# A change to a kernel

A Trainium2 kernel in raw Bass. Each change is traced through the code before it is run; then its result is given, and at the end why.

## The inputs

The reference program's inputs, by name, type and shape:

~~~text
L0_attn_x: float32 [4, 512, 256]
L0_attn_Wq: float32 [256, 256]
L0_attn_bq: float32 [256]
L0_attn_Wk: float32 [256, 256]
L0_attn_bk: float32 [256]
L0_attn_Wv: float32 [256, 256]
L0_attn_bv: float32 [256]
L0_attn_Wo: float32 [256, 256]
L0_attn_bo: float32 [256]
L0_ffn_ln_gamma: float32 [256]
L0_ffn_ln_beta: float32 [256]
L0_ffn_spline_bases: float32 [64, 4, 16]
L0_ffn_spline_slopes: float32 [64, 4, 16]
L0_ffn_output_scale: float32 [64]
~~~

## The kernel

This version passes the check below. Parts that the changes do not touch are left out, as marked.

~~~python
from contextlib import ExitStack
# ... lines 2 to 7 stand in the diff
ACT = mybir.ActivationFunctionType
AX = mybir.AxisListType
P = 128
NB, SEQ, F = 4, 512, 256
T = SEQ // P
NT = NB * T
KC = F // P
H, DH = 4, 64
UB = H * T
NU = NB * UB
NTILE, DS, GRID = 64, 4, 16
# ... lines 19 to 34 stand in the diff
X_STATS, X_NORM = (-16, -15), (-14, -13)
FILLING = ("ft", "o", "yt", "key", "oht", "ga")
POST = {"ft": 1, "o": 3, "stats": 5, "residual": 7, "x1_stats": 8, "yn": 10, "yt": 10, "key": 12,
# ... lines 38 to 44 stand in the diff
def post_slot(name, j):
    at = base_slot(j) + (POST if j < len(GROUPS) - N_LATE else LATE_POST)[name]
    return max(at, post_slot(name, j - 1)) if j else at
def all_fills():
    fills = [(UB * b + at, name, b) for b in range(NB) for name, at in (PREP if b else FIRST_PREP).items()]
    fills += [(post_slot(name, j), name, j) for j in range(len(GROUPS)) for name in FILLING]
    return sorted(fills, key=lambda f: f[0])
FILLS = all_fills()
ORDER = {(name, i): at for at, (_, name, i) in enumerate(FILLS)}
OTHERS = len(FILLS)
LAST_SLOT = post_slot("extremes", len(GROUPS) - 1)
def bank_of(name, i):
    return ORDER[name, i] % 2
def filled_count(name, i):
    return ORDER[name, i] // 2 + 1
def on_dve(g):
    return g % 4 == 3
def sandwich(nc, x, wq, bq, wk, bk, wv, bv, wo, bo, gamma, beta, bases, slopes, oscale, consts, out):
    with ExitStack() as ctx:
        def sb(name, shape, dt=F32):
            return ctx.enter_context(nc.sbuf_tensor(name, shape, dt))
        def sem(name):
            return ctx.enter_context(nc.semaphore(name))
        x_in = sb("x_in", [P, NT, F])
        x1 = sb("x1", [P, NT, F])
        xn = sb("xn", [P, T, F])
        xnT_hi, xnT_lo = sb("xnT_hi", [P, KC, SEQ], F32R), sb("xnT_lo", [P, KC, SEQ], F32R)
        W = {n: sb("w" + n, [P, KC, F]) for n in "qkvo"}
        W_hi = {n: sb(f"w{n}_hi", [P, KC, F], F32R) for n in "qkv"}
        W_lo = {n: sb(f"w{n}_lo", [P, KC, F], F32R) for n in "qkv"}
        bqk = sb("bqk", [P, 2, KC])
        bias_qk = sb("bias_qk", [P, 2, KC])
        bv_rows = sb("bv_rows", [P, F])
        bo_rows = sb("bo_rows", [P, F])
        gbT = sb("gbT", [P, 2, KC])
        cst = sb("cst", [P, CW])
        ident_b = sb("ident_b", [P, P], BF16)
        q_hi, q_lo = sb("q_hi", [P, 2, KC, SEQ], F32R), sb("q_lo", [P, 2, KC, SEQ], F32R)
        k_hi, k_lo = sb("k_hi", [P, 2, KC, SEQ], F32R), sb("k_lo", [P, 2, KC, SEQ], F32R)
# ... lines 84 to 88 left out
        feats = sb("feats", [P, GT, F])
        featsT = sb("featsT", [P, GT, KC, P])
        attn = sb("attn", [P, GT, F])
        yn = sb("yn", [P, GT, F])
        signT = sb("signT", [P, KC, GT * P], BF16)
        route = sb("route", [P, KC, NTILE], BF16)
        slp = sb("slp", [P, KC, GRID])
        ssum = sb("ssum", [P, KC])
        ssgn = sb("ssgn", [P, KC])
        keys = sb("keys", [P, GT, NTILE])
        kmax = sb("kmax", [P, GT])
        onehot = sb("onehot", [P, NT, NTILE], BF16)
        onehotT = sb("onehotT", [NTILE, NT, P], BF16)
        table = sb("table", [NTILE, TW])
        table_rest = sb("table_rest", [NTILE, TW])
        table_b = [sb(f"table_b{i}", [NTILE, TW], BF16) for i in range(3)]
        G = sb("G", [P, NT, TW])
        pick = sb("pick", [P, 2, GT, F])
        far = sb("far", [P, 2, GT, NTILE])
        nsl = sb("nsl", [P, NT, DS])
        xsl = sb("xsl", [P, NT, DS])
        tmn = sb("tmn", [P, 2, GT])
        acc = sb("acc", [P, 2, NTILE])
# ... lines 112 to 116 left out
        mva = sb("mva", [P, NT, 2])
        ra = sb("ra", [P, NT])
# ... lines 119 to 121 left out
        nm1 = sb("nm1", [P, NT])
        r1 = sb("r1", [P, NT])
        vy = sb("vy", [P, NT])
        sy = sb("sy", [P, NT])
        vt = [sb(f"vt{i}", [P, NT]) for i in range(5)]
        mhalf = sb("mhalf", [P, NT])
        phalf = sb("phalf", [P, NT])
        tmm = sb("tmm", [NTILE, 2])
        tmm_rest = sb("tmm_rest", [NTILE, 2])
        tmm_b = [sb(f"tmm_b{i}", [NTILE, 2], BF16) for i in range(3)]
# ... lines 132 to 148 stand in the diff
        put = sb("put", [P, NT, F])
        res = x_in
        psS = [ctx.enter_context(nc.psum_tensor(f"psS{i}", [P, SEQ], F32)) for i in range(NS)]
        psT = ctx.enter_context(nc.psum_tensor("psT", [P, SEQ], F32))
        psV = [ctx.enter_context(nc.psum_tensor(f"psV{i}", [P, SEQ], F32)) for i in range(2)]
        psX = [ctx.enter_context(nc.psum_tensor(f"psX{i}", [P, SEQ], F32)) for i in range(2)]
# ... lines 155 to 161 stand in the diff
        w_lo_ready = {n: sem(f"w{n}_lo_ready") for n in "qkv"}
        bqk_loaded, gbT_loaded, slp_loaded = sem("bqk_loaded"), sem("gbT_loaded"), sem("slp_loaded")
        bo_loaded, table_loaded, stored = sem("bo_loaded"), sem("table_loaded"), sem("stored")
        ones_set, ident_b_ready, table_ready = sem("ones_set"), sem("ident_b_ready"), sem("table_ready")
        bias_ready, ssum_ready, ssgn_ready, route_ready = (sem("bias_ready"), sem("ssum_ready"),
                                                           sem("ssgn_ready"), sem("route_ready"))
        x_stats, x_rstd, xn_ready = sem("x_stats"), sem("x_rstd"), sem("xn_ready")
        filled = [sem("filled0"), sem("filled1")]
        xnT_hi_ready, xnT_ready = sem("xnT_hi_ready"), sem("xnT_ready")
        qk_hi_ready, qk_ready, v_ready = sem("qk_hi_ready"), sem("qk_ready"), sem("v_ready")
        scores_ready, max_ready, probs_ready = sem("scores_ready"), sem("max_ready"), sem("probs_ready")
        turned, turned_act, turned_dve = sem("turned"), sem("turned_act"), sem("turned_dve")
# ... lines 174 to 183 left out
        scales_ready, var3_ready, r3_ready, c_ready = (sem("scales_ready"), sem("var3_ready"),
                                                       sem("r3_ready"), sem("c_ready"))
        rows_ready, put_ready, put_dve, res_ready = (sem("rows_ready"), sem("put_ready"), sem("put_dve"),
                                                     sem("res_ready"))
        dve_chain, pool_chain = sem("dve_chain"), sem("pool_chain")
# ... lines 189 to 193 left out
                    "ft": (featsT_ready, i + 1), "o": (o_copied, i + 1), "yt": (sign_ready, i + 1),
                    "key": (key_copied, i + 1), "oht": (onehotT_ready, i + 1), "ga": (gathered, i + 1)}[name]
        def run(attention, tasks, turned_weights=lambda s: None, evacuate_first=False):
            tasks = sorted(tasks, key=lambda task: task[:2])
            for s in range(min(0, tasks[0][0]), max(LAST_SLOT, NU + WEIGH) + 1):
                now = [task for task in tasks if task[0] == s]
                first = [task for task in now if evacuate_first and task[1] < OTHERS]
                for _, _, step, i in first:
# ... lines 202 to 212 stand in the diff
            return [(s, OTHERS, emit, i)]
        def post(name, emit):
            return [(post_slot(name, j), OTHERS, emit, j) for j in range(len(GROUPS))]
        class Chain:
            def __init__(self, eng, s):
                self.eng, self.s, self.n = eng, s, 0
            def __call__(self, ins):
                self.n += 1
                ins.then_inc(self.s, 1)
                self.eng.wait_ge(self.s, self.n)
        def spread(eng, n):
# ... lines 224 to 231 stand in the diff
            def load_x(b):
                sp.dma_start(x_in[:, T * b:T * b + T], x[b].rearrange("(p t) f -> p t f", t=T)).then_inc(x_loaded, 16)
            load_x(0)
            for n, w in (("q", wq), ("k", wk), ("v", wv)):
                sp.dma_start(W[n][:], w.rearrange("(c p) n -> p c n", p=P)).then_inc(w_loaded[n], 16)
            sp.dma_start(bv_rows[:], bv.unsqueeze(0).broadcast_to([P, F])).then_inc(bv_loaded, 16)
            sp.dma_start(slp[:], slopes.rearrange("(c n) j g -> (n j) c g", c=KC)).then_inc(slp_loaded, 16)
            sp.dma_start(W["o"][:], wo.rearrange("(c p) n -> p c n", p=P)).then_inc(w_loaded["o"], 16)
            sp.dma_start(bo_rows[:], bo.unsqueeze(0).broadcast_to([P, F])).then_inc(bo_loaded, 16)
            with nc.allow_non_contiguous_dma(reason="256 factors, one to a partition"):
                for i, v in enumerate((gamma, beta)):
                    sp.dma_start(gbT[:, i, :], v.rearrange("(c p) -> p c", p=P)).then_inc(gbT_loaded, 16)
            for dst, src in ((table[:, TG:TG + DS * GRID], bases.rearrange("n j g -> n (j g)")),
                             (table[:, TS:TS + DS * GRID], slopes.rearrange("n j g -> n (j g)")),
                             (table[:, TGA:TGA + 1], oscale.unsqueeze(1)),
# ... lines 247 to 252 left out
            for b in range(NB):
                for i in range(2):
                    sp.wait_ge(res_ready, 2 * b + i + 1)
                    sp.dma_start(out[b].rearrange("(p t) f -> p t f", t=T)[:, 2 * i:2 * i + 2],
                                 res[:, T * b + 2 * i:T * b + 2 * i + 2]).then_inc(stored, 16)
            sp.wait_ge(stored, 16 * 2 * NB)
        @block.gpsimd
        def _(pool):
            chain = Chain(pool, pool_chain)
            def x_scale(b):
                pool.wait_ge(x_stats, b + 1)
                chain(pool.tensor_scalar(vt[0][:, 0:T], mvx[:, :, 1], EPS, None, ALU.add))
                pool.tensor_tensor(rx[:], vt[0][:, 0:T], mhalf[:, 0:T], ALU.pow).then_inc(x_rstd, 1)
            def attn_scale(j):
                n, size = GROUPS[j]
                r = slice(n, n + size)
                pool.wait_ge(a_stats, j + 1)
                chain(pool.tensor_scalar(vt[1][:, r], mva[:, r, 1], EPS, None, ALU.add))
                pool.tensor_tensor(ra[:, r], vt[1][:, r], mhalf[:, r], ALU.pow).then_inc(a_rstd, 1)
            def yn_scale(j):
                n, size = GROUPS[j]
                r = slice(n, n + size)
                pool.wait_ge(x1_stats, j + 1)
                chain(pool.tensor_scalar(vt[2][:, r], mv1[:, r, 1], 1.0 + EPS, EPS * EPS, ALU.mult, ALU.add))
                chain(pool.tensor_tensor(r12[:, r], vt[2][:, r], mhalf[:, r], ALU.pow))
                chain(pool.tensor_scalar(nm1[:, r], mv1[:, r, 0], -1.0, None, ALU.mult))
                pool.tensor_tensor(nb12[:, r], nm1[:, r], r12[:, r], ALU.mult).then_inc(x1_scale, 1)
            def later_scales(j):
                n, size = GROUPS[j]
                r = slice(n, n + size)
                chain(pool.tensor_scalar(vt[3][:, r], mv1[:, r, 1], EPS, None, ALU.add))
                chain(pool.tensor_tensor(r1[:, r], vt[3][:, r], mhalf[:, r], ALU.pow))
# ... lines 285 to 290 stand in the diff
                pool.wait_ge(onehot_ready, j + 1)
                if j >= 2:
                    pool.wait_ge(nsl_ready, j - 1)
                for i in range(size):
                    ins = pool.tensor_tensor(pick[:, j % 2, i, :].rearrange("p (n j) -> p n j", j=DS),
                                             yn[:, i, :].rearrange("p (n j) -> p n j", j=DS),
                                             onehot[:, n + i, :].unsqueeze(2).broadcast_to([P, NTILE, DS]),
                                             ALU.mult)
# ... lines 299 to 302 left out
            def split_table(_):
                pool.wait_ge(table_loaded, 16 * 5)
                chain(pool.tensor_copy(table_b[0][:], table[:]))
                chain(pool.tensor_tensor(table_rest[:], table[:], table_b[0][:], ALU.subtract))
                chain(pool.tensor_copy(table_b[1][:], table_rest[:]))
                pool.tensor_tensor(table_b[2][:], table_rest[:], table_b[1][:],
                                   ALU.subtract).then_inc(table_ready, 1)
            tasks = at_slot(0, split_table)
            for b in range(NB):
                tasks += at_slot(UB * b + X_STATS[1], x_scale, b)
# ... lines 313 to 327 stand in the diff
                act.wait_ge(filled[bank_of(name, i)], filled_count(name, i))
                return psX[bank_of(name, i)]
            def xn_turned(c):
                def step(b):
                    ps = await_fill(f"xt{c}", b)
                    act.copy(xnT_hi[:, c, :], ps[:]).then_inc(xnT_hi_ready, 1)
                return step
            def projected(name, m):
# ... lines 336 to 341 left out
            def feats_turned(j):
                size = GROUPS[j][1]
                ps = await_fill("ft", j)
                act.copy(featsT[:, 0:size].rearrange("p t c q -> p (t c q)"),
                         ps[:, 0:size * F]).then_inc(featsT_ready, 1)
            def normalize_y(j):
                n, size = GROUPS[j]
# ... lines 349 to 355 left out
            def signs(j):
                size = GROUPS[j][1]
                ps = await_fill("yt", j)
                for c in range(KC):
# ... lines 360 to 362 left out
            def onehot_turned(j):
                n, size = GROUPS[j]
                ps = await_fill("oht", j)
                act.copy(onehotT[:, n:n + size, :].rearrange("q n p -> q (n p)"),
                         ps[0:NTILE, :].bitcast(BF16)[:, 0:size * P]).then_inc(onehotT_ready, 1)
            def rows_gathered(j):
                n, size = GROUPS[j]
                ps = await_fill("ga", j)
                act.copy(G[:, n:n + size, :].rearrange("p n w -> p (n w)"),
# ... lines 372 to 378 left out
            def copy_turned(g):
# ... lines 380 to 382 left out
                act.copy(probsT[:, g % 4, :], psT[:]).then_inc(turned_act, 1)
            def attention(s):
                if s < NU:
                    exp(s)
            def turned_weights(s):
                if 0 <= s - TURN < NU and not on_dve(s - TURN):
                    copy_turned(s - TURN)
            act.dma_start(cst[:], consts).then_inc(consts_loaded, 16)
            with nc.allow_non_contiguous_dma(reason="256 biases, one to a partition"):
                for i, v in enumerate((bq, bk)):
# ... lines 393 to 400 left out
            def slope_signs(_):
                act.wait_ge(ssum_ready, 1)
                act.activation(ssgn[:], ssum[:], ACT.Sign).then_inc(ssgn_ready, 1)
                act.wait_ge(gbT_loaded, 32)
            tasks = evacuate("xt0", xn_turned(0)) + evacuate("xt1", xn_turned(1))
            for m in range(KC):
                tasks += evacuate(f"q{m}", projected("q", m)) + evacuate(f"k{m}", projected("k", m))
            tasks += evacuate("ft", feats_turned) + post("yn", normalize_y) + evacuate("yt", signs)
# ... lines 409 to 415 stand in the diff
                                   scale=c1[:, n:n + 1]).then_inc(rows_ready, 1)
        @block.vector
        def _(dve):
            chain = Chain(dve, dve_chain)
            def await_fill(name, i):
                dve.wait_ge(filled[bank_of(name, i)], filled_count(name, i))
                return psX[bank_of(name, i)]
            def aggregate(mean_var, six, count, done):
# ... lines 424 to 426 left out
            def x_statistics(at):
                b, i = at
# ... lines 429 to 435 left out
            def x_norm(at):
                b, i = at
                dve.wait_ge(x_rstd, b + 1)
                for t in (2 * i, 2 * i + 1):
                    ins = dve.tensor_scalar(xn[:, t, :], x_in[:, T * b + t, :], mvx[:, t, 0:1],
                                            rx[:, t:t + 1], ALU.subtract, ALU.mult)
                ins.then_inc(xn_ready, 1)
            def xn_low(c):
                def step(b):
                    ps = await_fill(f"xt{c}", b)
                    dve.wait_ge(xnT_hi_ready, 2 * b + c + 1)
                    dve.tensor_tensor(xnT_lo[:, c, :], ps[:], xnT_hi[:, c, :], ALU.subtract).then_inc(xnT_ready, 1)
                return step
            def projected_low(name, m):
                def step(b):
# ... lines 451 to 453 left out
                    dve.scalar_tensor_tensor(out=lo[:, b % 2, m, :], in0=ps[:], scalar=bias_qk[:, i, m:m + 1],
                                             in1=hi[:, b % 2, m, :], op0=ALU.add,
                                             op1=ALU.subtract).then_inc(qk_ready, 1)
                return step
            def values(name, t0):
                def step(b):
                    ps = await_fill(name, b)
                    for t in (t0, t0 + 1):
                        ins = dve.tensor_tensor(
                            V[:, b % 2, t, :, 0:DH],
                            ps[:, (t - t0) * F:(t - t0 + 1) * F].rearrange("p (h d) -> p h d", h=H),
                            bv_rows[:].rearrange("p (h d) -> p h d", h=H), ALU.add)
                    ins.then_inc(v_ready, 1)
                return step
            def row_max(g):
                dve.wait_ge(scores_ready, g + 1)
                dve.tensor_reduce(nmax[:, g % 8:g % 8 + 1], psS[g % NS][:], AX.X, ALU.max,
                                  negate=True).then_inc(max_ready, 1)
            def copy_turned(g):
# ... lines 473 to 475 left out
                dve.tensor_copy(probsT[:, g % 4, :], psT[:]).then_inc(turned_dve, 1)
            def head_norm(n):
# ... lines 478 to 480 left out
                at = next(n - n0 for n0, size in GROUPS if n0 <= n < n0 + size)
                dve.tensor_tensor(feats[:, at, :].rearrange("p (h d) -> p h d", h=H), o[:, :, 0:DH],
                                  rsum[:, n % 2, :].unsqueeze(2).broadcast_to([P, H, DH]),
                                  ALU.mult).then_inc(feats_ready, 1)
            def attn_copy(j):
                size = GROUPS[j][1]
# ... lines 487 to 489 left out
                dve.tensor_tensor(attn[:, 0:size, :], ps[:, 0:size * F].rearrange("p (t f) -> p t f", t=size),
                                  bo_rows[:].unsqueeze(1).broadcast_to([P, size, F]),
                                  ALU.add).then_inc(o_copied, 1)
            def attn_statistics(j):
                n, size = GROUPS[j]
# ... lines 495 to 498 left out
                aggregate(lambda t: mva[:, n + t, :], st6a, size, a_stats)
            def residual(j):
                n, size = GROUPS[j]
                dve.wait_ge(a_rstd, j + 1)
                for i in range(size):
                    ins = dve.scalar_tensor_tensor(out=x1[:, n + i, :], in0=attn[:, i, :],
                                                   scalar=ra[:, n + i:n + i + 1], in1=x_in[:, n + i, :],
                                                   op0=ALU.mult, op1=ALU.add)
                ins.then_inc(x1_ready, 1)
            def x1_statistics(j):
                n, size = GROUPS[j]
# ... lines 510 to 514 left out
            def choose(j):
                n, size = GROUPS[j]
                ps = await_fill("key", j)
                ks = keys[:, 0:size, :]
                dve.tensor_tensor(ks, ps[:, 0:size * NTILE].rearrange("p (t n) -> p t n", t=size),
                                  tie.unsqueeze(1).broadcast_to([P, size, NTILE]), ALU.add).then_inc(key_copied, 1)
                dve.wait_ge(key_copied, j + 1)
                chain(dve.tensor_reduce(kmax[:, 0:size], ks, AX.X, ALU.max))
                dve.tensor_tensor(onehot[:, n:n + size, :], ks,
                                  kmax[:, 0:size].unsqueeze(2).broadcast_to([P, size, NTILE]),
                                  ALU.is_equal).then_inc(onehot_ready, 1)
                dve.wait_ge(onehot_ready, j + 1)
                dve.tensor_scalar(far[:, j % 2, 0:size, :], onehot[:, n:n + size, :], -2 * FAR, FAR, ALU.mult, ALU.add)
            def picked_features(j):
                n, size = GROUPS[j]
                dve.wait_ge(picked, j + 1)
                dve.tensor_reduce(nsl[:, n:n + size, :], pick[:, j % 2, 0:size, :].rearrange("p t (n j) -> p t j n", j=DS),
                                  AX.X, ALU.add).then_inc(nsl_ready, 1)
            def extremes(j):
                n, size = GROUPS[j]
                r = slice(n, n + size)
                dve.wait_ge(nsl_ready, j + 1)
                dve.wait_ge(gathered, j + 1)
                chain(dve.tensor_tensor(xsl[:, r, :], nsl[:, r, :], G[:, r, TBE:TBE + DS], ALU.mult))
                chain(dve.tensor_tensor(xsl[:, r, :], xsl[:, r, :], G[:, r, TBT:TBT + DS], ALU.add))
                dve.tensor_reduce(tmn[:, 0, 0:size], xsl[:, r, :], AX.X, ALU.min)
                chain(dve.tensor_reduce(tmn[:, 1, 0:size], xsl[:, r, :], AX.X, ALU.max, negate=True))
# ... lines 542 to 550 left out
            def attention(s):
                if s < NU:
                    row_max(s)
            def turned_weights(s):
                if 0 <= s - TURN < NU and on_dve(s - TURN):
                    copy_turned(s - TURN)
            def low_parts(_):
                for n, f in (("q", 0.5), ("k", 1.0), ("v", 1.0)):
                    dve.wait_ge(w_loaded[n], 16)
                    dve.wait_ge(w_hi_ready[n], 1)
                    dve.scalar_tensor_tensor(out=W_lo[n][:].rearrange("p c f -> p (c f)"),
                                             in0=W[n][:].rearrange("p c f -> p (c f)"), scalar=f,
                                             in1=W_hi[n][:].rearrange("p c f -> p (c f)"),
                                             op0=ALU.mult, op1=ALU.subtract).then_inc(w_lo_ready[n], 1)
                dve.wait_ge(bias_ready, 1)
                dve.wait_ge(bv_loaded, 16)
            def route_signs(_):
                dve.wait_ge(slp_loaded, 16)
                dve.tensor_reduce(ssum[:], slp[:], AX.X, ALU.add).then_inc(ssum_ready, 1)
# ... lines 570 to 572 left out
            def route_matrix(_):
                dve.wait_ge(ssgn_ready, 1)
                for c in range(KC):
                    ins = dve.tensor_scalar(route[:, c, :], rmask[:, c, :], ssgn[:, c:c + 1], None, ALU.mult)
# ... lines 577 to 579 left out
            for n in range(NT):
                tasks += at_slot(H * n + H + WEIGH, head_norm, n)
# ... lines 582 to 590 left out
            for m in range(KC):
                tasks += evacuate(f"q{m}", projected_low("q", m)) + evacuate(f"k{m}", projected_low("k", m))
            tasks += evacuate("va", values("va", 0)) + evacuate("vb", values("vb", 2))
            run(attention, tasks, turned_weights)
            dve.wait_ge(accT_ready, 1)
            chain(dve.tensor_reduce(tmm[:], psT[0:NTILE, 0:2 * P].rearrange("p (e n) -> p e n", e=2),
                                    AX.X, ALU.min))
            chain(dve.tensor_copy(tmm_b[0][:], tmm[:]))
            chain(dve.tensor_tensor(tmm_rest[:], tmm[:], tmm_b[0][:], ALU.subtract))
            chain(dve.tensor_copy(tmm_b[1][:], tmm_rest[:]))
            dve.tensor_tensor(tmm_b[2][:], tmm_rest[:], tmm_b[1][:], ALU.subtract).then_inc(tmm_ready, 1)
            dve.wait_ge(lohi_filled, 1)
            chain(dve.tensor_copy(lohi[:], psS[0][:, 0:2 * NT].rearrange("p (n e) -> p n e", e=2)))
            chain(dve.scalar_tensor_tensor(out=rden[:], in0=lohi[:, :, 1], scalar=-1.0,
                                           in1=lohi[:, :, 0], op0=ALU.mult, op1=ALU.subtract))
            chain(dve.tensor_scalar(rden[:], rden[:], 1e-8, None, ALU.add))
            dve.reciprocal(rden[:], rden[:])
            chain(dve.tensor_tensor(u16[:], xsl[:], lohi[:, :, 0].unsqueeze(2).broadcast_to([P, NT, DS]),
                                    ALU.subtract))
# ... lines 610 to 680 stand in the diff
                def step(i):
                    at = ORDER[name, i]
                    if at >= 2:
                        pe.wait_ge(*copied_out(FILLS[at - 2][1], FILLS[at - 2][2]))
                    pe.wait_ge(*source(i))
                    emit(psX[at % 2], i).then_inc(filled[at % 2], 1)
                return step
            def turn_xn(c):
# ... lines 689 to 693 left out
            def parts(out, a_hi, a_lo, b_hi, b_lo, first, last):
                pe.matmul(out, a_hi, b_lo, start=first, stop=False)
                pe.matmul(out, a_lo, b_hi, start=False, stop=False)
                return pe.matmul(out, a_hi, b_hi, start=False, stop=last)
            def project(name, m):
                cols = slice(m * P, (m + 1) * P)
                def emit(ps, b):
                    if b == 0 and m == 0:
                        pe.wait_ge(w_lo_ready[name], 1)
                    for c in range(KC):
                        ins = parts(ps[:], W_hi[name][:, c, cols], W_lo[name][:, c, cols],
                                    xnT_hi[:, c, :], xnT_lo[:, c, :], c == 0, c == KC - 1)
                    return ins
                return emit
            def project_v(t0):
                def emit(ps, b):
                    if b == 0 and t0 == 0:
                        pe.wait_ge(w_lo_ready["v"], 1)
                    for t in (t0, t0 + 1):
                        rows = slice(t * P, (t + 1) * P)
                        for c in range(KC):
                            ins = parts(ps[:, (t - t0) * F:(t - t0 + 1) * F], xnT_hi[:, c, rows],
                                        xnT_lo[:, c, rows], W_hi["v"][:, c, :], W_lo["v"][:, c, :],
                                        c == 0, c == KC - 1)
                    return ins
                return emit
            def turn_feats(ps, j):
                for i in range(GROUPS[j][1]):
                    for c in range(KC):
                        ins = pe.transpose(ps[:, i * F + c * P:i * F + (c + 1) * P],
                                           feats[:, i, c * P:(c + 1) * P], ident)
                return ins
            def project_o(ps, j):
                if j == 0:
                    pe.wait_ge(w_loaded["o"], 16)
                for i in range(GROUPS[j][1]):
                    for c in range(KC):
                        ins = pe.matmul(ps[:, i * F:(i + 1) * F], featsT[:, i, c, :], W["o"][:, c, :],
                                        start=(c == 0), stop=(c == KC - 1))
                return ins
            def turn_yn(ps, j):
                for c in range(KC):
                    for i in range(GROUPS[j][1]):
# ... lines 737 to 739 left out
            def key_sums(ps, j):
                if j == 0:
                    pe.wait_ge(route_ready, 1)
                for i in range(GROUPS[j][1]):
                    for c in range(KC):
                        ins = pe.matmul(ps[:, i * NTILE:(i + 1) * NTILE], signT[:, c, i * P:(i + 1) * P],
                                        route[:, c, :], start=(c == 0), stop=(c == KC - 1))
                return ins
            def turn_onehot(ps, j):
                n, size = GROUPS[j]
                if j == 0:
                    pe.wait_ge(ident_b_ready, 1)
                for i in range(size):
                    ins = pe.transpose(ps[0:NTILE, :].bitcast(BF16)[:, i * P:(i + 1) * P],
                                       onehot[:, n + i, :], ident_b[:])
                return ins
            def gather_rows(ps, j):
                n, size = GROUPS[j]
# ... lines 758 to 764 left out
            def scores(g):
                b, h, t = g // UB, g % H, g % UB // H
                if t == 0 and h % 2 == 0:
                    pe.wait_ge(qk_ready, 4 * b + h + 2)
                if g >= NS:
                    pe.wait_ge(probs_ready, g - NS + 1)
                rows = slice(DH * (h % 2), DH * (h % 2) + DH)
                m, qs = h // 2, slice(t * P, (t + 1) * P)
# ... lines 773 to 782 stand in the diff
                    copied(g - 1)
                for k in range(T):
                    ins = pe.transpose(psT[:, k * P:(k + 1) * P], probs[:, g % 4, k * P:(k + 1) * P], ident)
                ins.then_inc(turned, 1)
            def weighted(g):
                b, h, n = g // UB, g % H, g // H
                copied(g)
                if g % UB == 0:
                    pe.wait_ge(v_ready, 2 * b + 2)
                if h == 0 and n >= 2:
                    pe.wait_ge(feats_ready, n - 1)
                for k in range(T):
                    ins = pe.matmul(psV[n % 2][:, h * (DH + 1):(h + 1) * (DH + 1)],
                                    probsT[:, g % 4, k * P:(k + 1) * P], V[:, b % 2, k, h, :],
                                    start=(k == 0), stop=(k == T - 1))
                ins.then_inc(pv_done, 1)
# ... lines 799 to 808 stand in the diff
                return lambda j: (s, j + 1)
            steps = {
                "xt0": fill("xt0", turn_xn(0), by_batch(xn_ready, 2)),
                "xt1": fill("xt1", turn_xn(1), by_batch(xn_ready, 2)),
                "va": fill("va", project_v(0), by_batch(xnT_ready, 2)),
                "vb": fill("vb", project_v(2), by_batch(xnT_ready, 2)),
                "ft": fill("ft", turn_feats, lambda j: (feats_ready, sum(GROUPS[j]))),
                "o": fill("o", project_o, by_group(featsT_ready)),
                "yt": fill("yt", turn_yn, by_group(yn_ready)),
                "key": fill("key", key_sums, by_group(sign_ready)),
                "oht": fill("oht", turn_onehot, by_group(onehot_ready)),
                "ga": fill("ga", gather_rows, by_group(onehotT_ready)),
            }
            for m in range(KC):
                for name in "qk":
                    steps[f"{name}{m}"] = fill(f"{name}{m}", project(name, m), by_batch(xnT_ready, 2))
            pe.wait_ge(consts_loaded, 16)
# ... lines 826 to 832 stand in the diff
            ins.then_inc(accT_ready, 1)
            pe.wait_ge(tmm_ready, 1)
            for n in range(NT):
                for k in (2, 1, 0):
                    ins = pe.matmul(psS[0][:, 2 * n:2 * n + 2], onehotT[:, n, :], tmm_b[k][:],
                                    start=(k == 2), stop=(k == 0))
            ins.then_inc(lohi_filled, 1)
_INS = ["L0_attn_x", "L0_attn_Wq", "L0_attn_bq", "L0_attn_Wk", "L0_attn_bk", "L0_attn_Wv", "L0_attn_bv",
        "L0_attn_Wo", "L0_attn_bo", "L0_ffn_ln_gamma", "L0_ffn_ln_beta", "L0_ffn_spline_bases",
        "L0_ffn_spline_slopes", "L0_ffn_output_scale"]
def shape_constants(np):
    c = np.zeros((P, CW), np.float32)
    c[:, 0:P] = np.eye(P)
    feature = np.arange(KC)[None, :, None] * P + np.arange(P)[:, None, None]
    tile = np.arange(NTILE)[None, None, :]
    mask = (1024 * (feature // (F // NCL) == tile // (NTILE // NCL)) + 8 * (feature // DS == tile))
# ... lines 849 to 855 stand in the diff
    import concourse.bacc as _bacc
    from concourse.bass_utils import run_bass_kernel_spmd as _run
    nc = _bacc.Bacc("TRN2", target_bir_lowering=False, num_devices=1)
    arrays = {f"in_{n}": _np.ascontiguousarray(inputs[n]) for n in _INS}
    arrays["in_shape_constants"] = shape_constants(_np)
    args = [nc.dram_tensor(n, a.shape, mybir.dt.from_np(a.dtype), kind="ExternalInput").ap()
            for n, a in arrays.items()]
    args.append(nc.dram_tensor("out_dram", (NB, SEQ, F), F32, kind="ExternalOutput").ap())
# ... lines 864 to 866 left out
~~~

## The check

Each version is built for the chip and then run in the instruction-level simulator with its race detector on. The run must end, and the outputs must be finite and agree with the reference within bounds. A version can fail by a data race, a semaphore race, a deadlock, NaN or inf, wrong values, a read of memory that it has not written, or a refusal by the build. The simulator fills memory that was never written with NaN and refuses most reads of bytes that still belong to an earlier tile.

## Change 1, to the kernel above

~~~diff
--- before.py
+++ after.py
@@ -2,6 +2,7 @@
 import concourse.bass as bass
 from concourse import mybir
 F32 = mybir.dt.float32
+I32 = mybir.dt.int32
 F32R = mybir.dt.float32r
 BF16 = mybir.dt.bfloat16
 ALU = mybir.AluOpType
@@ -19,16 +20,20 @@
 NCL = 8
 EPS = 1e-5
 FAR = 1e38
-MAGIC = 1.5 * 2.0 ** 23
 TW = 2 * DS * GRID + 1 + 2 * DS
 TG, TS, TGA, TBE = 0, DS * GRID, 2 * DS * GRID, 2 * DS * GRID + 1
 TBT = TBE + DS
-CW = P + KC * NTILE + NTILE + GRID
+CW = P + KC * NTILE + NTILE
 GROUPS = [(n, 2) for n in range(0, NT - 2, 2)] + [(NT - 2, 1), (NT - 1, 1)]
 GT = 2
-CHUNKS = [(0, NT // 2), (NT // 2, NT // 2)]
+HALVES = [(0, NT // 2), (NT // 2, NT // 2)]
+BY_POOL = 6
 WARM_UP = 30
-TURN, WEIGH = 3, 4
+WHEN = (0, 2, 1)
+TURN = 3
+PE_ORDER = "wt"
+PE_ORDER2 = ""
+WEIGH = 5
 NS = 3
 PREP = {"xt0": -12, "xt1": -11, "q0": -10, "k0": -8, "q1": -7, "k1": -5, "va": -4, "vb": -3}
 FIRST_PREP = {"xt0": -12, "xt1": -11, "q0": -10, "k0": -9, "q1": -8, "k1": 0, "va": 1, "vb": 2}
@@ -38,7 +43,7 @@
         "oht": 14, "ga": 15, "picked": 15, "later": 16, "extremes": 17}
 LATE_POST = {"ft": 1, "o": 2, "stats": 3, "residual": 4, "x1_stats": 4, "yn": 4, "yt": 4, "key": 5,
              "oht": 6, "ga": 7, "picked": 7, "later": 8, "extremes": 8}
-N_LATE = 3
+N_LATE = 0
 def base_slot(j):
     n, size = GROUPS[j]
     return (n + size) * H - 1 + WEIGH
@@ -132,17 +137,14 @@
         lohi = sb("lohi", [P, NT, 2])
         rden = sb("rden", [P, NT])
         u16 = sb("u16", [P, NT, DS])
-        gi = sb("gi", [P, NT, DS])
-        over = sb("over", [P, NT, DS])
-        xloc = sb("xloc", [P, NT, DS])
-        piece = sb("piece", [P, NT * DS // 2, GRID])
-        hit = sb("hit", [P, NT // 2, 2 * DS, GRID])
-        coef = sb("coef", [P, NT, 2 * DS])
+        bit = sb("bit", [P, 2, NT, DS])
         delta = sb("delta", [P, NT, DS])
         sq = sb("sq", [P, NT, DS])
         s1 = sb("s1", [P, NT])
         s2 = sb("s2", [P, NT])
         r3 = sb("r3", [P, NT])
+        ym = sb("ym", [P, NT])
+        shift = sb("shift", [P, NT])
         c1 = sb("c1", [P, NT])
         c0 = sb("c0", [P, NT])
         rows_b = sb("rows_b", [P, NT, F])
@@ -155,7 +157,6 @@
         ident = cst[:, 0:P]
         rmask = cst[:, P:P + KC * NTILE].rearrange("p (c n) -> p c n", c=KC)
         tie = cst[:, P + KC * NTILE:P + KC * NTILE + NTILE]
-        steps16 = cst[:, P + KC * NTILE + NTILE:CW]
         x_loaded, consts_loaded, bv_loaded = sem("x_loaded"), sem("consts_loaded"), sem("bv_loaded")
         w_loaded = {n: sem("w_loaded_" + n) for n in "qkvo"}
         w_hi_ready = {n: sem(f"w{n}_hi_ready") for n in "qkv"}
@@ -202,11 +203,14 @@
                     step(i)
                 if s >= 0:
                     attention(s)
-                for task in now:
-                    if task not in first:
-                        task[2](task[3])
-                if s >= 0:
-                    turned_weights(s)
+                for when in WHEN:
+                    if when == 2:
+                        if s >= 0:
+                            turned_weights(s)
+                        continue
+                    for task in now:
+                        if task not in first and (task[1] >= OTHERS) == when:
+                            task[2](task[3])
         def evacuate(name, emit):
             return [(at + 1, ORDER[name, i], emit, i) for at, filled_by, i in FILLS if filled_by == name]
         def at_slot(s, emit, i=0):
@@ -224,8 +228,6 @@
             return eng.tensor_tensor(put[:, n, :].rearrange("p (n j) -> p n j", j=DS),
                                      onehot[:, n, :].unsqueeze(2).broadcast_to([P, NTILE, DS]),
                                      delta[:, n:n + 1, :].broadcast_to([P, NTILE, DS]), ALU.mult)
-        def by_pool(n):
-            return n % 3 == 2
         block = ctx.enter_context(nc.Block())
         @block.sync
         def _(sp):
@@ -285,6 +287,8 @@
                 chain(pool.tensor_tensor(vt[4][:, r], r1[:, r], r1[:, r], ALU.mult))
                 chain(pool.tensor_tensor(vy[:, r], vt[4][:, r], mv1[:, r, 1], ALU.mult))
                 chain(pool.tensor_scalar(vt[3][:, r], vy[:, r], EPS, None, ALU.add))
+                pool.tensor_tensor(ym[:, r], nm1[:, r], r1[:, r], ALU.mult)
+                pool.tensor_tensor(shift[:, r], mva[:, r, 0], ra[:, r], ALU.mult)
                 pool.tensor_tensor(sy[:, r], vt[3][:, r], phalf[:, r], ALU.pow).then_inc(scales_ready, 1)
             def pick_features(j):
                 n, size = GROUPS[j]
@@ -313,15 +317,12 @@
             tasks += post("stats", attn_scale) + post("x1_stats", yn_scale) + evacuate("key", pick_features)
             tasks += post("later", later_scales)
             run(lambda s: None, tasks)
-            for k, (n0, size) in enumerate(CHUNKS):
+            pool.wait_ge(var3_ready, 1)
+            for n0, size in HALVES:
                 r = slice(n0, n0 + size)
-                pool.wait_ge(var3_ready, k + 1)
                 pool.tensor_tensor(r3[:, r], s2[:, r], mhalf[:, r], ALU.pow).then_inc(r3_ready, 1)
-            for k, (n0, size) in enumerate(CHUNKS):
-                pool.wait_ge(c_ready, k + 1)
-                for n in range(n0, n0 + size):
-                    if by_pool(n):
-                        spread(pool, n).then_inc(put_ready, 1)
+            for n in range(NT - BY_POOL, NT):
+                spread(pool, n).then_inc(put_ready, 1)
         @block.scalar
         def _(act):
             def await_fill(name, i):
@@ -409,7 +410,7 @@
             tasks += evacuate("oht", onehot_turned) + evacuate("ga", rows_gathered)
             tasks += at_slot(1, slope_signs)
             run(attention, tasks, turned_weights, evacuate_first=True)
-            for k, (n0, size) in enumerate(CHUNKS):
+            for k, (n0, size) in enumerate(HALVES):
                 act.wait_ge(c_ready, k + 1)
                 for n in range(n0, n0 + size):
                     act.activation(rows_b[:, n, :], x1[:, n, :], ACT.Identity, bias=c0[:, n:n + 1],
@@ -610,71 +611,62 @@
             chain(dve.tensor_tensor(u16[:], u16[:], rden[:].unsqueeze(2).broadcast_to([P, NT, DS]), ALU.mult))
             chain(dve.tensor_scalar(u16[:], u16[:], 0.0, 1.0 - 1e-6, ALU.max, ALU.min))
             chain(dve.tensor_scalar(u16[:], u16[:], float(GRID), None, ALU.mult))
-            chain(dve.tensor_scalar(gi[:], u16[:], MAGIC, MAGIC, ALU.add, ALU.subtract))
-            chain(dve.tensor_tensor(over[:], gi[:], u16[:], ALU.is_gt))
-            chain(dve.tensor_tensor(gi[:], gi[:], over[:], ALU.subtract))
-            dve.tensor_tensor(xloc[:], u16[:], gi[:], ALU.subtract)
-            def evaluate(k, n0, size):
-                r = slice(n0, n0 + size)
-                pc = piece[:, 0:size * DS, :]
-                ht = hit[:, 0:size]
-                chain(dve.tensor_tensor(pc, gi[:, r, :].rearrange("p n j -> p (n j)").unsqueeze(2)
-                                        .broadcast_to([P, size * DS, GRID]),
-                                        steps16.unsqueeze(1).broadcast_to([P, size * DS, GRID]), ALU.is_equal))
-                pcf = pc.rearrange("p (n j) g -> p n (j g)", j=DS)
-                for e in range(2):
-                    ins = dve.tensor_tensor(ht[:, :, e * DS:(e + 1) * DS, :].rearrange("p n j g -> p n (j g)"),
-                                            G[:, r, e * DS * GRID:(e + 1) * DS * GRID], pcf, ALU.mult)
+            half = GRID // 2
+            while half:
+                now = bit[:, half.bit_length() % 2]
+                chain(dve.tensor_scalar(now, u16[:], float(half), None, ALU.is_ge))
+                for e, first in ((0, TG), (1, TS)):
+                    pieces = G[:, :, first:first + DS * GRID].rearrange("p n (j g) -> p n j g", j=DS)
+                    ins = dve.copy_predicated(pieces[:, :, :, 0:half],
+                                              now.bitcast(I32).unsqueeze(3).broadcast_to([P, NT, DS, half]),
+                                              pieces[:, :, :, half:2 * half])
+                    if e == 0:
+                        dve.scalar_tensor_tensor(out=u16[:], in0=now, scalar=-float(half), in1=u16[:],
+                                                 op0=ALU.mult, op1=ALU.add)
                 chain(ins)
-                chain(dve.tensor_reduce(coef[:, r, :], ht, AX.X, ALU.add))
-                chain(dve.tensor_tensor(delta[:, r, :], coef[:, r, DS:2 * DS], xloc[:, r, :], ALU.mult))
-                chain(dve.tensor_tensor(delta[:, r, :], delta[:, r, :], coef[:, r, 0:DS], ALU.add))
-                chain(dve.tensor_tensor(delta[:, r, :], delta[:, r, :],
-                                        G[:, r, TGA:TGA + 1].broadcast_to([P, size, DS]), ALU.mult))
-                dve.tensor_reduce(s1[:, r], delta[:, r, :], AX.X, ALU.add)
-                chain(dve.tensor_tensor(sq[:, r, :], nsl[:, r, :],
-                                        sy[:, r].unsqueeze(2).broadcast_to([P, size, DS]), ALU.mult))
-                chain(dve.scalar_tensor_tensor(out=sq[:, r, :], in0=sq[:, r, :], scalar=2.0, in1=delta[:, r, :],
-                                               op0=ALU.mult, op1=ALU.add))
-                dve.tensor_scalar(s1[:, r], s1[:, r], 1.0 / F, None, ALU.mult)
-                chain(dve.tensor_tensor(sq[:, r, :], sq[:, r, :], delta[:, r, :], ALU.mult))
-                dve.tensor_tensor(c0[:, r], s1[:, r], s1[:, r], ALU.mult)
-                chain(dve.tensor_reduce(s2[:, r], sq[:, r, :], AX.X, ALU.add))
-                chain(dve.scalar_tensor_tensor(out=s2[:, r], in0=s2[:, r], scalar=1.0 / F, in1=vy[:, r],
-                                               op0=ALU.mult, op1=ALU.add))
-                dve.scalar_tensor_tensor(out=s2[:, r], in0=s2[:, r], scalar=EPS, in1=c0[:, r],
-                                         op0=ALU.add, op1=ALU.subtract).then_inc(var3_ready, 1)
-            def constants(k, n0, size):
+                half //= 2
+            base = G[:, :, TG:TG + DS * GRID].rearrange("p n (j g) -> p n j g", j=DS)[:, :, :, 0]
+            slope = G[:, :, TS:TS + DS * GRID].rearrange("p n (j g) -> p n j g", j=DS)[:, :, :, 0]
+            chain(dve.tensor_tensor(delta[:], slope, u16[:], ALU.mult))
+            chain(dve.tensor_tensor(delta[:], delta[:], base, ALU.add))
+            dve.wait_ge(scales_ready, len(GROUPS))
+            dve.tensor_tensor(sq[:], nsl[:], sy[:].unsqueeze(2).broadcast_to([P, NT, DS]), ALU.mult)
+            chain(dve.tensor_tensor(delta[:], delta[:], G[:, :, TGA:TGA + 1].broadcast_to([P, NT, DS]), ALU.mult))
+            chain(dve.scalar_tensor_tensor(out=sq[:], in0=sq[:], scalar=2.0, in1=delta[:],
+                                           op0=ALU.mult, op1=ALU.add))
+            dve.tensor_reduce(s1[:], delta[:], AX.X, ALU.add)
+            chain(dve.tensor_tensor(sq[:], sq[:], delta[:], ALU.mult))
+            dve.tensor_scalar(s1[:], s1[:], 1.0 / F, None, ALU.mult)
+            chain(dve.tensor_reduce(s2[:], sq[:], AX.X, ALU.add))
+            dve.tensor_tensor(c0[:], s1[:], s1[:], ALU.mult)
+            chain(dve.scalar_tensor_tensor(out=s2[:], in0=s2[:], scalar=1.0 / F, in1=vy[:],
+                                           op0=ALU.mult, op1=ALU.add))
+            dve.scalar_tensor_tensor(out=s2[:], in0=s2[:], scalar=EPS, in1=c0[:],
+                                     op0=ALU.add, op1=ALU.subtract).then_inc(var3_ready, 1)
+            chain(dve.tensor_tensor(ym[:], ym[:], s1[:], ALU.subtract))
+            by_dve = NT - BY_POOL
+            spread_first = 5
+            for n in range(spread_first):
+                spread(dve, n).then_inc(put_dve, 1)
+            for k, (n0, size) in enumerate(HALVES):
                 r = slice(n0, n0 + size)
                 dve.wait_ge(r3_ready, k + 1)
-                dve.tensor_tensor(delta[:, r, :], delta[:, r, :],
-                                  r3[:, r].unsqueeze(2).broadcast_to([P, size, DS]), ALU.mult)
-                chain(dve.tensor_tensor(c1[:, r], r1[:, r], r3[:, r], ALU.mult))
-                dve.tensor_tensor(s1[:, r], s1[:, r], r3[:, r], ALU.mult)
-                dve.tensor_tensor(s2[:, r], mva[:, r, 0], ra[:, r], ALU.mult)
-                chain(dve.tensor_tensor(c0[:, r], nm1[:, r], c1[:, r], ALU.mult))
-                chain(dve.tensor_tensor(c0[:, r], c0[:, r], s1[:, r], ALU.subtract))
-                chain(dve.tensor_tensor(c0[:, r], c0[:, r], s2[:, r], ALU.subtract))
-                dve.tensor_scalar(c1[:, r], c1[:, r], 1.0, None, ALU.add).then_inc(c_ready, 1)
-            def finish(n0, size):
-                for n in range(n0, n0 + size):
-                    if not by_pool(n):
-                        spread(dve, n).then_inc(put_dve, 1)
-                for n in range(n0, n0 + size):
-                    dve.wait_ge(rows_ready, n + 1)
-                    if by_pool(n):
-                        dve.wait_ge(put_ready, (n + 1) // 3)
-                    else:
-                        dve.wait_ge(put_dve, n + 1 - (n + 1) // 3)
-                    ins = dve.tensor_tensor(res[:, n, :], rows_b[:, n, :], put[:, n, :], ALU.add)
-                    if n % 2:
-                        ins.then_inc(res_ready, 1)
-            dve.wait_ge(scales_ready, len(GROUPS))
-            for k, (n0, size) in enumerate(CHUNKS):
-                evaluate(k, n0, size)
-            for k, (n0, size) in enumerate(CHUNKS):
-                constants(k, n0, size)
-                finish(n0, size)
+                dve.tensor_tensor(c1[:, r], r1[:, r], r3[:, r], ALU.mult)
+                chain(dve.tensor_tensor(c0[:, r], ym[:, r], r3[:, r], ALU.mult))
+                dve.tensor_scalar(c1[:, r], c1[:, r], 1.0, None, ALU.add)
+                dve.tensor_tensor(c0[:, r], c0[:, r], shift[:, r], ALU.subtract).then_inc(c_ready, 1)
+                for n in range(max(n0, spread_first), min(n0 + size, by_dve)):
+                    spread(dve, n).then_inc(put_dve, 1)
+            for n in range(NT):
+                if n < by_dve:
+                    dve.wait_ge(put_dve, n + 1)
+                else:
+                    dve.wait_ge(put_ready, n + 1 - by_dve)
+                dve.wait_ge(rows_ready, n + 1)
+                ins = dve.scalar_tensor_tensor(out=res[:, n, :], in0=put[:, n, :], scalar=r3[:, n:n + 1],
+                                               in1=rows_b[:, n, :], op0=ALU.mult, op1=ALU.add)
+                if n % 2:
+                    ins.then_inc(res_ready, 1)
         @block.tensor
         def _(pe):
             def fill(name, emit, source):
@@ -773,10 +765,11 @@
                 parts(psS[g % NS][:], q_hi[rows, b % 2, m, qs], q_lo[rows, b % 2, m, qs],
                       k_hi[rows, b % 2, m, :], k_lo[rows, b % 2, m, :], True, True).then_inc(scores_ready, 1)
             def copied(g):
+                by_dve = sum(on_dve(i) for i in range(g + 1))
                 if on_dve(g):
-                    pe.wait_ge(turned_dve, g // 4 + 1)
+                    pe.wait_ge(turned_dve, by_dve)
                 else:
-                    pe.wait_ge(turned_act, (g + 1) - (g + 1) // 4)
+                    pe.wait_ge(turned_act, g + 1 - by_dve)
             def transposes(g):
                 pe.wait_ge(probs_ready, g + 1)
                 if g >= 1:
@@ -799,10 +792,17 @@
             def attention(s):
                 if s < NU:
                     scores(s)
-                if 0 <= s - WEIGH < NU:
-                    weighted(s - WEIGH)
-                if 0 <= s - TURN < NU:
-                    transposes(s - TURN)
+                for what in PE_ORDER:
+                    if what == "w" and 0 <= s - WEIGH < NU:
+                        weighted(s - WEIGH)
+                    if what == "t" and 0 <= s - TURN < NU:
+                        transposes(s - TURN)
+            def attention2(s):
+                for what in PE_ORDER2:
+                    if what == "w" and 0 <= s - WEIGH < NU:
+                        weighted(s - WEIGH)
+                    if what == "t" and 0 <= s - TURN < NU:
+                        transposes(s - TURN)
             def by_batch(s, per):
                 return lambda b: (s, per * (b + 1))
             def by_group(s):
@@ -826,7 +826,7 @@
             for _ in range(WARM_UP):
                 pe.transpose(psT[:, 0:P], ident, ident)
             pe.wait_ge(ones_set, 1)
-            run(attention, [(at, ORDER[name, i], steps[name], i) for at, name, i in FILLS])
+            run(attention, [(at, ORDER[name, i], steps[name], i) for at, name, i in FILLS], attention2)
             pe.wait_ge(acc_ready, 1)
             for e in range(2):
                 ins = pe.transpose(psT[0:NTILE, e * P:(e + 1) * P], acc[:, e, :], ident)
@@ -849,7 +849,6 @@
     c[:, P:P + KC * NTILE] = mask.reshape(P, KC * NTILE)
     n = np.arange(NTILE)
     c[:, P + KC * NTILE:P + KC * NTILE + NTILE] = 128 * (NCL - 1 - n // NCL) + (NCL - 1 - n % NCL)
-    c[:, P + KC * NTILE + NTILE:] = np.arange(GRID)
     return c
 def kernel(**inputs):
     import numpy as _np
~~~

### Trace

1. Hunks in order.
 - Header: `I32` added; `MAGIC` and the 16 `steps16` columns go. `CHUNKS` becomes `HALVES`. `BY_POOL = 6`, `WHEN`, `PE_ORDER` are new. `WEIGH` 4→5, `N_LATE` 3→0.
 - Buffers: `gi, over, xloc, piece, hit, coef` go; `bit`, `ym`, `shift` come.
 - `run`: order becomes evacuations, turned weights, other tasks.
 - Pool: `later_scales` writes `ym`, `shift`; the tail computes both `r3` halves after one wait, then spreads n = 10..15.
 - ACT: only the renamed `HALVES`.
 - DVE tail: lookup by four `copy_predicated` rounds; new constants and finish.
 - PE: `copied` counts by sum; `weighted` issues before `transposes`; `attention2` has an empty order.

2. Constants. `CW` falls by 16, and both the `steps16` slice and its fill in `shape_constants` are removed. `tie` still ends at the new `CW`. SBUF shrinks: 768 + 2048 + 4096 + 512 bytes leave, and 512 + 128 arrive.

3. Schedule. NT = 16 gives 9 groups. `base_slot` is 12, 20, .. 60 for j = 0..6, then 64 and 68. With `N_LATE = 0`, every group uses `POST`. `LAST_SLOT` = 68 + 17 = 85, and the loop runs through 85, while the last `weighted` is at slot 63 + 5 = 68. All work is visited.

4. Can a fill deadlock on `copied_out(FILLS[at - 2])`? Three fills in one slot would let the third wait on a DVE evacuation placed after `row_max` of the next slot, whose scores PE has not issued. For regular groups the fills fall at ft 5, o 7, yt 6, key 0, oht 2, ga 3 modulo 8, all distinct. PREP fills fall at 4, 5, 6, 8, 9, 11, 12, 13 modulo 16, also distinct. Tail: j=5 has 53, 55, 62, 64, 66, 67; j=6 has 61, 63, 70, 72, 74, 75; j=7 has 65, 67, 74, 76, 78, 79; j=8 has 69, 71, 78, 80, 82, 83. The most is two (67, 74, 78). The fill two back is therefore in an earlier slot, evacuated no later than this one after scores already issued. No cycle.

5. Do single buffers survive four-slot spacing in the tail?
 - `featsT`: o(7) is at 67, ahead of ft(8) at 69; `feats_turned(8)` awaits ft(8), and the Trainium skill's TensorE page says matmuls complete in program order.
 - `attn`: `residual(7)` at 71 precedes `attn_copy(8)` at 72; `residual(6)` at 67 precedes 68.
 - `signT`: key(7) at 76 precedes yt(8) at 78.
 - `far`: choose(8) at 81 follows extremes(6) at 77.
 - `pick`: slot 0 is reused by j=8 at 81 after `nsl_ready` 7, from `picked_features(6)` at 75.
 - `yn`: `normalize_y(8)` at 78 overwrites what `pick_features(7)` reads at 77. Its wait is in left-out lines 349-355. Regular groups already overwrite at base+18 what was read at base+13, so slot position was never the guard; the unseen wait cannot be decided here. Pool 77 does not depend on ACT 78, so a wait there would not cycle.

6. Attention with `WEIGH = 5`, slot s = 20: `scores(20)` needs `probs_ready` 18, from exp(17). `weighted(15)` runs `copied(15)`: `by_dve` = 4, so `turned_dve` ≥ 4, reached in slot 18. `transposes(17)` runs `copied(16)`: 17 − 4 = 13 ACT copies, reached in slot 19. First trip: `weighted(0)` at slot 5 needs `v_ready` 2; va and vb evacuate at slots 2 and 3. Last: `weighted(63)` at 68, then `head_norm(15)` at 4·15 + 9 = 69.
 `probsT[:, g % 4]` is rewritten at slot g+3, and its old reader `weighted(g-4)` was issued at g+1, ahead of `transposes(g)`, which the copy depends on. For psV, `weighted(4n)` at 4n+5 awaits `feats_ready` n−1, made by `head_norm(n-2)` at 4n+1. ft(j) at base+1 awaits a head norm in that same DVE slot, whose inputs PE issued at slot base. These edges point backward.

7. New `run` order: `(task[1] >= OTHERS) == when` maps False to 0 and True to 1, so each task runs exactly once. On DVE and ACT a turned copy waits for transposes issued before that slot's fills. ACT `yn` after its turned copy feeds PE yt in the same slot, again after the transposes. Acyclic.

8. Pool additions. `ym` reads `nm1`, chained in `yn_scale`, and chained `r1`. `shift` reads `mva`, behind `a_stats`, and `ra`. Is `ra` visible, since its writer increments only `a_rstd`? DVE `residual` waits on `a_rstd`, and its result feeds `x1_stats`, on which Pool waits before `later_scales`. Ordered. Do `ym` and `shift` precede `scales_ready`? The increment rides on the later `sy`. Each core serves its own partitions in order, and completion joins all eight, as the GPSIMD page describes. DVE awaits all 9 before use.

9. Predicated lookup. `half` = 8, 4, 2, 1 uses `bit` index 0, 1, 0, 1. Mask write is chained. Round 8 copies columns 8:16 over 0:8; round 1 copies 1:2 over 0:1. Source and destination are disjoint. The mask is fp32 0.0 or 1.0 seen as I32, hence zero or nonzero. `u16` subtracts `half` between the two copies, neither of which reads it; the final `chain(ins)` covers all three, with DVE a strict FIFO. Copies use SBUF and 3 free dims ([NT, DS, half] with steps 137, 16, 1), within the 4-D tensor layout the SBUF page describes. G was produced behind `gathered` for every group in `extremes`. For u = 13.4 the rounds give 8, 4, no 2, 1, leaving piece 13 and 0.4, the old floor and remainder.

10. DVE statistics. `sq` is covered by the chained `delta` scale; the `s1` reduce by chained `sq *= delta`; scaled `s1` by the chained `s2` reduce; `c0` by the chained `s2` step. `var3_ready` reaches 1, matching Pool's wait. `delta` is not rewritten after it, so Pool's spreads read stable bytes.

11. Finish. DVE spreads n = 0..4, then 5..7, then 8, 9: `put_dve` reaches 10, waits ask n+1. Pool gives 6; n = 10 asks 1, n = 15 asks 6. `r3_ready` asks 1 then 2. `c1` is chained through `c0`; `c_ready` follows both final writes. Algebra: c0 = (nm1·r1 − s1)·r3 − mean·ra, equal to the old expression, and r3 now multiplies `put` in the final op. `res_ready` rises at odd n, eight times, as the stores ask.

12. Weighing: the riskiest new access is the in-place predicated copy into `G`, closed by `chain(ins)` and disjoint column ranges. The tighter tail spacing closes through fill order for `featsT` and `signT` and through `nsl_ready` for `pick`; the wait for `yn` is unprinted. No printed line yields a fault, so a pass is the forecast.

Verdict before the run: it passes the check (chance of passing: 84 in 100).

### Result

The version passed the check.

## Why change 1 passed

A near version failed with a data race:

~~~text
RaceCondition: Single-core race (core 0)
READ(ym) without proper synchronization with prior op WRITE(ym) which is DVE instruction #452, but this READ is only synchronized with DVE instructions through #451.
Prior Instruction I-1773 : DVE TensorTensor out=[dt.float32@ym_set:[[16, 128], [1, 16]]] in=[dt.float32@ym_set:[[16, 128], [1, 16]], dt.float32@s1_set:[[16, 128], [1, 16]]] op=AluOpType.subtract 
Current Instruction I-1781 : DVE TensorTensor out=[dt.float32@c0_set:[[16, 128], [1, 8]]] in=[dt.float32@ym_set:[[16, 128], [1, 8]], dt.float32@r3_set:[[16, 128], [1, 8]]] op=AluOpType.mult  update:S[dve_chain]++1
~~~

From that version to this one:

~~~diff
--- before.py
+++ after.py
@@ -644,5 +644,5 @@
             dve.scalar_tensor_tensor(out=s2[:], in0=s2[:], scalar=EPS, in1=c0[:],
                                      op0=ALU.add, op1=ALU.subtract).then_inc(var3_ready, 1)
-            dve.tensor_tensor(ym[:], ym[:], s1[:], ALU.subtract)
+            chain(dve.tensor_tensor(ym[:], ym[:], s1[:], ALU.subtract))
             by_dve = NT - BY_POOL
             spread_first = 5
~~~

The place that could most easily break is the in-place update of `ym`. DVE writes it with `chain(dve.tensor_tensor(ym[:], ym[:], s1[:], ALU.subtract))` and later reads it in `chain(dve.tensor_tensor(c0[:, r], ym[:, r], r3[:, r], ALU.mult))`.

The wait on `r3_ready` does not cover that write. Pool computes `r3` after `var3_ready`, whose increment rides on the `s2` instruction just before the `ym` update. The five `spread` calls in between increment `put_dve`, but DVE waits on it only in the last loop.

The near version lacks only `chain(...)`. Its message names DVE #452, the subtract into `ym` (I-1773), and the multiply into `c0` (I-1781). It says that the read is synchronized only through #451, likely the `s2` instruction that carries `var3_ready`. With `chain`, the write increments `dve_chain` and DVE waits for that count before it goes on.

The deciding rule, shown by the message, is that program order on DVE does not count as synchronization between a write and a later read. The Trainium skill's VectorE page likewise says that DRAIN does not make a same-engine read-after-write safe. It also reports that one intervening DVE op removed the stale read it measured. Five spreads intervene here, so harm on a chip from the near version is unclear (not run).

The trace in hindsight. The forecast was right. Steps 10 and 11 cover most of the tail's dependencies, but neither names the DVE write of `ym` or its `chain`, the one line that separates this version from the racing one. Step 8 checks only Pool's `ym`, and step 12 gives the riskiest access to the predicated copy.

Recounted and sound: 9 groups, `LAST_SLOT` 85, `copied(16)` asking 13, masks for 8, 4, 2, 1, `put_dve` reaching 10, and eight `res_ready` increments.

Step 5 left the `yn` overwrite open because its wait is in left-out lines. The pass settles that doubt for the simulator, not for the chip.

To carry over. When a DVE tail gains an in-place update that a later DVE instruction reads, check that the update itself, or a later DVE compute instruction, carries an increment waited for before the read, or that an explicit drain stands between them; a round trip through Pool started by the previous instruction's increment does not cover it.
